# A change to a kernel

A Trainium2 kernel in Tile. Each change is traced through the code before it is run; then its result is given, and at the end why.

## The inputs

From the reference program:

~~~python
kernel_name = 'mk_gnn_preln_d2_gnn_r8_8cc54d'
~~~

The reference program's inputs, by name, type and shape:

~~~text
x: float32 [12500, 64]
src: int32 [212500]
dst: int32 [212500]
edge_attr_64: float32 [212500, 64]
L0_gnn_W1: float32 [64, 128]
L0_gnn_b1: float32 [128]
L0_gnn_W2: float32 [128, 64]
L0_gnn_b2: float32 [64]
L0_gnn_bn_gamma: float32 [64]
L0_gnn_bn_beta: float32 [64]
L1_gnn_W1: float32 [64, 64]
L1_gnn_b1: float32 [64]
L1_gnn_W2: float32 [64, 64]
L1_gnn_b2: float32 [64]
L1_gnn_ln_w: float32 [1]
L1_gnn_ln_b: float32 [1]
~~~

## The kernel

This version passes the check below. Parts that the changes do not touch are left out, as marked.

~~~python
from contextlib import ExitStack
import concourse.bass as bass
import concourse.tile as tile
from concourse import mybir
from concourse.masks import make_identity
from concourse._compat import with_exitstack
F32 = mybir.dt.float32
I32 = mybir.dt.int32
AF = mybir.ActivationFunctionType
ALU = mybir.AluOpType
AX = mybir.AxisListType
N, E, D, H = 12500, 212500, 64, 128
P, NB = 125, 100
NT = E // P
GW = 0.8
EPS = 1e-5
def row_bcast(v, n, p=P):
    return bass.AP(tensor=v.tensor, offset=v.offset, ap=[[0, p], [1, n]])
def blocks(a, w):
    return a.rearrange("(s p) w -> p s w", p=P)
@with_exitstack
def general_path(ctx, tc, x, src, dst, ea, w1, b1, w2, b2, gam, bet, c1, d1, c2, d2, lnw, lnb, out):
    nc = tc.nc
    const = ctx.enter_context(tc.tile_pool(name="g_const", bufs=1))
    big = ctx.enter_context(tc.tile_pool(name="g_big", bufs=1))
    work = ctx.enter_context(tc.tile_pool(name="g_work", bufs=2))
    psum = ctx.enter_context(tc.tile_pool(name="g_psum", bufs=1, space=bass.MemoryType.PSUM))
    dram = ctx.enter_context(tc.tile_pool(name="g_dram", bufs=1, space=bass.MemoryType.DRAM))
    ident = const.tile([128, 128], F32, name="g_ident")
    make_identity(nc, ident)
    ones = const.tile([P, P], F32, name="g_ones")
    nc.vector.memset(ones, 1.0)
    W1 = const.tile([D, H], F32, name="g_w1")
    nc.sync.dma_start(W1, w1)
    W2 = const.tile([H, D], F32, name="g_w2")
    nc.sync.dma_start(W2, w2)
    C1 = const.tile([D, D], F32, name="g_c1")
    nc.sync.dma_start(C1, c1)
    C2 = const.tile([D, D], F32, name="g_c2")
    nc.sync.dma_start(C2, c2)
    B1 = const.tile([H, 1], F32, name="g_b1")
    nc.sync.dma_start(B1, b1.rearrange("(p o) -> p o", o=1))
    B2 = const.tile([P, D], F32, name="g_b2")
    nc.sync.dma_start(B2, row_bcast(b2, D))
    GAM = const.tile([P, D], F32, name="g_gam")
    nc.sync.dma_start(GAM, row_bcast(gam, D))
    BET = const.tile([P, D], F32, name="g_bet")
    nc.sync.dma_start(BET, row_bcast(bet, D))
    D1 = const.tile([P, D], F32, name="g_d1")
    nc.sync.dma_start(D1, row_bcast(d1, D))
    D2 = const.tile([P, D], F32, name="g_d2")
    nc.sync.dma_start(D2, row_bcast(d2, D))
    LNW = const.tile([P, 1], F32, name="g_lnw")
    nc.sync.dma_start(LNW, row_bcast(lnw, 1))
    LNB = const.tile([P, 1], F32, name="g_lnb")
    nc.sync.dma_start(LNB, row_bcast(lnb, 1))
    table = dram.tile([N, D], F32, name="g_table")
    agg = dram.tile([N, D + 1], F32, name="g_agg")
    X = big.tile([P, NB, D], F32, name="g_x")
    Y = big.tile([P, NB, D], F32, name="g_y")
    T = big.tile([P, NB, D], F32, name="g_t")
    AG = big.tile([P, NB, D + 1], F32, name="g_ag")
    DIS = const.tile([P, NB], F32, name="g_dis")
    m = const.tile([P, NB], F32, name="g_m")
    v = const.tile([P, NB], F32, name="g_v")
    r = const.tile([P, NB], F32, name="g_r")
    s1 = const.tile([P, D], F32, name="g_s1")
    s2 = const.tile([P, D], F32, name="g_s2")
    q1 = const.tile([P, 1], F32, name="g_q1")
    q2 = const.tile([P, 1], F32, name="g_q2")
    nc.sync.dma_start(X, blocks(x, D))
    def wide(a):
        return a[:, :, None].to_broadcast([P, NB, D])
    def cols(a):
        return a[:, None, :].to_broadcast([P, NB, D])
    def inv_sqrt(o, a):
        nc.scalar.activation(o, a, AF.Sqrt)
        nc.vector.reciprocal(o, o)
    def ln_relu(o, a):
        nc.vector.tensor_reduce(m, a, AX.X, ALU.add)
        nc.vector.tensor_scalar(m, m, 1.0 / D, None, op0=ALU.mult)
        nc.vector.tensor_tensor(o, a, wide(m), ALU.subtract)
        nc.scalar.activation(T, o, AF.Square)
        nc.vector.tensor_reduce(v, T, AX.X, ALU.add)
        nc.vector.tensor_scalar(v, v, 1.0 / D, EPS, op0=ALU.mult, op1=ALU.add)
        inv_sqrt(r, v)
        nc.vector.tensor_tensor(o, o, wide(r), ALU.mult)
        nc.scalar.activation(o, o, AF.Relu)
    def propagate(with_ea):
# ... lines 90 to 92 left out
        with tc.For_i(0, NT, 1) as i:
            si = work.tile([P, 1], I32, name="g_si")
            nc.sync.dma_start(si, src[bass.ds(i * P, P)].rearrange("(p o) -> p o", o=1))
            di = work.tile([P, 1], I32, name="g_di")
            nc.sync.dma_start(di, dst[bass.ds(i * P, P)].rearrange("(p o) -> p o", o=1))
            msg = work.tile([P, D], F32, name="g_msg")
# ... lines 99 to 101 left out
            cur = work.tile([P, D + 1], F32, name="g_cur")
# ... lines 103 to 105 left out
            mx = work.tile([P, D + 1], F32, name="g_mx")
            nc.vector.memset(mx[:, D:], 1.0)
            if with_ea:
                et = work.tile([P, D], F32, name="g_et")
                nc.sync.dma_start(et, ea[bass.ds(i * P, P), :])
                nc.vector.tensor_add(mx[:, :D], msg, et)
            else:
                nc.vector.tensor_copy(mx[:, :D], msg)
            df = work.tile([P, 1], F32, name="g_df")
            nc.vector.tensor_copy(df, di)
            row = psum.tile([P, P], F32, name="g_row")
            nc.tensor.matmul(row, df.to_broadcast([P, P]), ident[:P, :P], start=True, stop=True)
            same = work.tile([P, P], F32, name="g_same")
            nc.vector.tensor_scalar(same, row, df, None, op0=ALU.is_equal)
            tot = psum.tile([P, D + 1], F32, name="g_tot")
            nc.tensor.matmul(tot, same, mx, start=True, stop=True)
            new = work.tile([P, D + 1], F32, name="g_new")
# ... lines 123 to 127 left out
    def linear(o, a, w, bias):
        for s in range(NB):
            pt = psum.tile([D, P], F32, name="g_pt")
            nc.tensor.transpose(pt, a[:, s, :], ident[:P, :P])
            at = work.tile([D, P], F32, name="g_at")
            nc.vector.tensor_copy(at, pt)
            po = psum.tile([P, D], F32, name="g_po")
            nc.tensor.matmul(po, at, w, start=True, stop=True)
            nc.vector.tensor_add(o[:, s, :], po, bias)
    def all_sum(o, a, n):
        ps = psum.tile([P, D], F32, name="g_ps")
        nc.tensor.matmul(ps[:, :n], ones, a, start=True, stop=True)
        nc.vector.tensor_copy(o, ps[:, :n])
# ... lines 141 to 144 left out
    for s in range(NB):
        pt = psum.tile([D, P], F32, name="g_pt")
        nc.tensor.transpose(pt, AG[:, s, :D], ident[:P, :P])
        at = work.tile([D, P], F32, name="g_at")
        nc.vector.tensor_copy(at, pt)
        pz = psum.tile([H, P], F32, name="g_pz")
        nc.tensor.matmul(pz, W1, at, start=True, stop=True)
        zt = work.tile([H, P], F32, name="g_zt")
        nc.scalar.activation(zt, pz, AF.Relu, bias=B1)
        po = psum.tile([P, D], F32, name="g_po")
# ... lines 155 to 170 left out
    for k, (w, bias) in enumerate(((C1, D1), (C2, D2))):
# ... lines 172 to 175 left out
        linear(Y, T, w, bias)
        nc.scalar.activation(Y, Y, AF.Relu, scale=(GW + (1.0 - GW)) if k == 0 else 1.0)
    nc.vector.tensor_reduce(q1, Y.rearrange("p s d -> p (s d)"), AX.X, ALU.add)
    all_sum(q1, q1, 1)
# ... lines 180 to 194 left out
G = 5
NG = N // G
WN = 250
NWIN = N // WN
GPW = WN // G
SPW = GPW // 2
CG = 100
NCH = NG // CG
BG = 10
SUB = 125
TS = 18
CAP = TS * 128
KT = TS // 2
BW = 40
BB = 10
SEG = 500
NSEG = E // SEG
HS = NB // 2
PC = 5
CK = 5
NCK = NB // CK
MAGIC = 12582912.0
YS = 1024.0
AS = 512.0
ACC = 92.0
N1, N2, N3 = 33, 39, 39
def band(w, t):
    return min(max(15 * (t // 2) - (22 if w == 2 * NWIN - 1 else 12), 0), SUB - BW)
def flat(v, n):
    return bass.AP(tensor=v.tensor, offset=v.offset, ap=[[1, n], [1, 1]])
class Steps:
    def __init__(self):
        self.now = 0
        self.due = {}
    def later(self, dt, fn, *args):
        self.due.setdefault(self.now + max(int(dt), 0), []).append((fn, args))
    def run(self):
        lst = self.due.get(self.now)
        while lst:
            fn, args = lst.pop(0)
            fn(*args)
    def tick(self):
        self.run()
        self.due.pop(self.now, None)
        self.now += 1
    def drain(self):
        while self.due:
            self.tick()
def fast_path(ctx, tc, bad, x, src, dst, ea, w1, b1, w2, b2, gam, bet, c1, d1, c2, d2, lnw, lnb, out):
    nc = tc.nc
    PS = bass.MemoryType.PSUM
    SP = [mybir.EngineType.SP]
    st = Steps()
    const = ctx.enter_context(tc.tile_pool(name="f_const", bufs=1))
    dram = ctx.enter_context(tc.tile_pool(name="f_dram", bufs=1, space=bass.MemoryType.DRAM))
    slot = ctx.enter_context(tc.tile_pool(name="f_slot", bufs=1))
    pbuild = ctx.enter_context(tc.tile_pool(name="f_pbuild", bufs=3, space=PS))
    pu = ctx.enter_context(tc.tile_pool(name="f_pu", bufs=3, space=PS))
    pm = ctx.enter_context(tc.tile_pool(name="f_pm", bufs=2, space=PS))
    live = {"mm": 0, "u": 0}
    def mm_tile():
        return pm.tile([128, 512], F32, name="f_mm")
    def with_mm(fn, *args):
        if live["mm"] >= 2:
            st.later(1, with_mm, fn, *args)
        else:
            live["mm"] += 1
            fn(*args)
    def free_mm():
        live["mm"] -= 1
    smp_i = const.tile([1, NSEG], I32, name="f_smp_i")
    nc.sync.dma_start(smp_i, dst.rearrange("(o k s) -> o k s", o=1, s=SEG)[:, :, 0])
    identf = const.tile([128, 128], F32, name="f_identf")
    make_identity(nc, identf)
    ident = const.tile([128, 128], F16, name="f_ident")
    nc.vector.tensor_copy(ident, identf)
    idents = const.tile([128, 128], F16, name="f_idents")
    nc.vector.tensor_scalar(idents, identf, 1.0 / AS, None, op0=ALU.mult)
    ones = const.tile([128, 128], F32, name="f_ones")
    nc.vector.memset(ones, 1.0)
    fl = const.tile([128, 8], F32, name="f_fl")
    nc.vector.memset(fl, 0.0)
    qb = const.tile([128, 1], F32, name="f_qb")
    nc.vector.memset(qb, -(SUB - 0.5) / WN)
    eps = const.tile([128, 1], F32, name="f_eps")
    nc.vector.memset(eps, EPS)
    rep = const.tile([128, WN, BG], F16, name="f_rep")
    ring = [const.tile([128, 255, BG], F16, name=f"f_ring{i}") for i in range(3)]
    for t in ring:
        nc.vector.memset(t[:, WN:, :], 1.0)
    thr = const.tile([128, NCH + 1], F32, name="f_thr")
    thh = const.tile([128, NCH + 1], F32, name="f_thh")
    shift = const.tile([128, 128], F32, name="f_shift")
    smp = const.tile([128, NSEG], F32, name="f_smp")
    off_all = const.tile([128, NCH + 1], F32, name="f_off")
    wst = const.tile([128, 1], I32, name="f_wst")
    wrow = const.tile([1, 128], I32, name="f_wrow")
    dis = const.tile([P, NB], F32, name="f_dis")
    dys = const.tile([P, NB], F32, name="f_dys")
    dyi = const.tile([P, NB], F32, name="f_dyi")
    dsg = const.tile([P, NB], F32, name="f_dsg")
    dsi = const.tile([P, NB], F32, name="f_dsi")
    bnd = const.tile([P, 1], F32, name="f_bnd")
    sig = const.tile([P, 1], F32, name="f_sig")
    ngs = 2 * (NWIN - min(N1, N2, N3))
    g0 = NWIN - ngs // 2
    srcs = const.tile([128, ngs, TS], I32, name="f_srcs")
    dva = const.tile([128, 2 * NWIN, TS], F16, name="f_dva")
    los = const.tile([128, BB + 1, TS], F32, name="f_los")
    nbs = const.tile([128, BB + 1, TS], F32, name="f_nbs")
    repb = const.tile([128, BW, TS], F16, name="f_repb")
    ea_sq = const.tile([D, NWIN], F32, name="f_ea_sq")
    marg = const.tile([128, WN], U16, name="f_marg")
    nc.vector.memset(marg, 0)
    jt = const.tile([128, G, CG], F16, name="f_jt")
    ones16 = const.tile([128, 1], F16, name="f_ones16")
    nc.vector.memset(ones16, 1.0)
    zrow = const.tile([1, WN], F16, name="f_zrow")
    nc.vector.memset(zrow, 0.0)
    st3 = const.tile([P, NWIN, 6], F32, name="f_st3")
    def stacked(w, n, name):
        t = const.tile([128, n], F32, name=name)
        nc.sync.dma_start(t[:D], w)
        nc.sync.dma_start(t[D:], w)
        return t
    def column(v, n, name):
        t = const.tile([n, 1], F32, name=name)
        nc.sync.dma_start(t, v.rearrange("(p o) -> p o", o=1))
        return t
    def rows(v, n, name):
        t = const.tile([P, n], F32, name=name)
        nc.sync.dma_start(t, row_bcast(v, n))
        return t
    htab = [dram.tile([N, 2 * D], F16, name=f"f_htab{i}") for i in range(3)]
    x1d = dram.tile([P, NB, D], F32, name="f_x1d")
    h2d = dram.tile([D, N], F32, name="f_h2d")
    degd = dram.tile([N], F32, name="f_degd")
    atd = [dram.tile([128, HS, WN], U16, name=f"f_atd{i}") for i in range(max(N1, N2, N3))]
    dst_seg = dst.rearrange("(k s) -> k s", s=SEG)
    src_blk, dst_blk = flat(src, E), flat(dst, E)
    xb = blocks(x, D)
    class Phase:
        pass
    ph = Phase()
    def open_work(tag, stack):
        en = stack.enter_context
        ph.work = en(tc.tile_pool(name=f"f_work{tag}", bufs=2, reuse_waits="tile"))
        ph.w4 = en(tc.tile_pool(name=f"f_w4{tag}", bufs=4, reuse_waits="tile"))
        ph.w3 = en(tc.tile_pool(name=f"f_w3{tag}", bufs=3, reuse_waits="tile"))
        ph.w1 = en(tc.tile_pool(name=f"f_w1{tag}", bufs=1, reuse_waits="tile"))
    def open_pool(stack, name, bufs, side="left"):
        return stack.enter_context(tc.tile_pool(name=name, bufs=bufs, side=side, reuse_waits="tile"))
    right = ExitStack()
    atp = open_pool(right, "f_at", 1, "right")
    ats = [atp.tile([128, HS + 1, WN], U16, name=f"f_at{i}") for i in range(2)]
    xs = []
    for k in range(2):
        t = ats[k][:P].rearrange("p s d -> p (s d)").bitcast(F32)
        xs.append(t[:, :HS * D].rearrange("p (s d) -> p s d", d=D))
        for a, b in ((0, 10), (10, 30), (30, HS)):
            nc.sync.dma_start(xs[k][:, a:b, :], xb[:, k * HS + a:k * HS + b, :])
    first = ExitStack()
    ph.sp = open_pool(first, "f_sp", 3, "right")
    ph.fw = open_pool(first, "f_fw", 2, "right")
    ph.f1 = open_pool(first, "f_f1", 1, "right")
    ph.f3 = open_pool(first, "f_f3", 3, "right")
    ph.msg = open_pool(first, "f_msg", 4, "right")
    ph.oh = open_pool(first, "f_oh", 3, "right")
    left = ExitStack()
    open_work("a", left)
    io_i = ph.w1.tile([128, WN], I32, name="f_io_i", tag="f_tmp")
    nc.gpsimd.iota(io_i, pattern=[[1, WN]], base=0, channel_multiplier=0)
    thr_i = ph.w1.tile([128, NCH + 1], I32, name="f_thr_i")
    nc.gpsimd.iota(thr_i[:, :NCH], pattern=[[CG * G, NCH]], base=0, channel_multiplier=G)
    nc.gpsimd.iota(thr_i[:, NCH:], pattern=[[0, 1]], base=0, channel_multiplier=SUB)
    dg_i = ph.w1.tile([128, 128], I32, name="f_dg_i")
    nc.gpsimd.iota(dg_i, pattern=[[-1, 128]], base=0, channel_multiplier=1)
    lo_i = ph.f1.tile([128, BB + 1, TS], I32, name="f_lo_i", tag="f_rows0")
    nc.gpsimd.iota(lo_i[:, :BB, :], pattern=[[0, BB], [15, KT], [0, 2]], base=-12, channel_multiplier=0)
    nc.gpsimd.iota(lo_i[:, BB, :], pattern=[[15, KT], [0, 2]], base=-22, channel_multiplier=0)
    nb_i = ph.f1.tile([128, BB + 1, TS], I32, name="f_nb_i", tag="f_rows1")
    nc.gpsimd.iota(nb_i, pattern=[[-SUB, BB + 1], [0, TS]], base=0, channel_multiplier=0)
    smp_r = smp_i.bitcast(F32)
    def samples():
        nc.vector.tensor_copy(smp_r, smp_i)
        ps = mm_tile()
        nc.tensor.matmul(ps[:, :NSEG], ones[:1, :], smp_r, start=True, stop=True)
        nc.scalar.copy(smp, ps[:, :NSEG])
    nc.vector.tensor_copy(thr, thr_i)
    nc.vector.tensor_scalar(thh, thr_i, -0.5, None, op0=ALU.add)
    def search1(col):
        jk = ph.f1.tile([128, SEG], F16, name="f_jk")
        n1 = ph.f1.tile([128, 1], F32, name="f_n1")
        nc.scalar.activation(jk[:, :NSEG], smp, AF.Sign, bias=thh[:, col:col + 1], scale=-1.0, accum_out=n1)
        rw = ph.f3.tile([128, 1], I32, name="f_rw")
        nc.vector.tensor_scalar(n1, n1, 0.5, 0.5 * NSEG - 1.0, op0=ALU.mult, op1=ALU.add)
        nc.vector.tensor_scalar(rw, n1, 0.0, None, op0=ALU.max)
        return rw
    def search2(rw):
        dr = ph.f1.tile([128, SEG], I32, name="f_dr")
        nc.gpsimd.indirect_dma_start(out=dr, out_offset=None, in_=dst_seg,
                                     in_offset=bass.IndirectOffsetOnAxis(ap=rw[:, :1], axis=0))
        return dr
    def search3(col, rw, dr, cap, sto):
        ct = ph.f1.tile([128, 1], F32, name="f_ct")
        jk = ph.f1.tile([128, SEG], F16, name="f_jk")
        nc.scalar.activation(jk, dr, AF.Sign, bias=thh[:, col:col + 1], scale=-1.0, accum_out=ct)
        nc.vector.tensor_scalar(ct, ct, 0.5, 0.5 * SEG, op0=ALU.mult, op1=ALU.add)
        off = off_all[:, col:col + 1]
        nc.vector.scalar_tensor_tensor(off, rw, float(SEG), ct, ALU.mult, ALU.add)
        nc.vector.tensor_scalar(sto, off, float(E - cap), None, op0=ALU.min)
    def wins_a():
        rw = search1(NCH)
        st.later(2, wins_b, rw)
    def wins_b(rw):
        st.later(2, wins_c, rw, search2(rw))
    def wins_c(rw, dr):
        search3(NCH, rw, dr, CAP, wst)
        nc.sync.dma_start(wrow, wst)
    nc.scalar.copy(rep, io_i[:, :, None].to_broadcast([128, WN, BG]))
    nc.scalar.copy(repb, io_i[:, :BW, None].to_broadcast([128, BW, TS]))
    nc.vector.tensor_scalar(los, lo_i, 0.0, float(SUB - BW), op0=ALU.max, op1=ALU.min)
    nc.vector.tensor_tensor(nbs, nb_i, los, ALU.subtract)
    nc.vector.tensor_copy(jt, io_i[:, :G, None].to_broadcast([128, G, CG]))
    nc.vector.tensor_scalar(shift, dg_i, 1.0, None, op0=ALU.is_equal)
    chunk = {}
    def lag(n, ch):
        return n if ch > 1 else (n + 1) // 2
    def chunk_a(ch):
        rw = search1(ch)
        st.later(lag(5, ch), chunk_b, ch, rw)
    def chunk_b(ch, rw):
        dr = search2(rw)
        st.later(lag(5, ch), chunk_c, ch, rw, dr)
    def chunk_c(ch, rw, dr):
        gs = ph.f1.tile([128, 1], I32, name="f_gst")
        search3(ch, rw, dr, 128, gs)
        st.later(lag(4, ch), chunk_d, ch, gs)
    def chunk_d(ch, gs):
        pair = []
        for nm, tab in (("f_gdi", dst_blk), ("f_gsi", src_blk))[:2 if 2 * ch < N2 else 1]:
            t = ph.f1.tile([128, 128], I32, name=nm)
            nc.gpsimd.indirect_dma_start(out=t, out_offset=None, in_=tab,
                                         in_offset=bass.IndirectOffsetOnAxis(ap=gs[:, :1], axis=0))
            pair.append(t)
        st.later(lag(6, ch), chunk_e, ch, *pair)
    def chunk_e(ch, di, si=None):
        r = di.bitcast(F32)
        nc.vector.tensor_scalar(r, di, thr[:, ch:ch + 1], None, op0=ALU.subtract)
        rc = ph.f1.tile([128, 128], F16, name="f_rc")
        nc.vector.tensor_scalar(rc, r, -0.5, 4.5, op0=ALU.max, op1=ALU.min)
        if si is None:
            st.later(lag(4, ch), with_mm, chunk_g, ch, rc)
            return
        sf = si.bitcast(F32)
        nc.scalar.copy(sf, si)
        q = ph.f1.tile([128, 128], F32, name="f_q")
        nc.scalar.activation(q, sf, AF.Identity, bias=qb, scale=1.0 / WN)
        st.later(lag(2, ch), chunk_f, ch, rc, sf, q)
    def chunk_f(ch, rc, sf, q):
        nc.vector.tensor_scalar(q, q, MAGIC, None, op0=ALU.add)
        nc.vector.tensor_scalar(q, q, -MAGIC, float(G), op0=ALU.add, op1=ALU.mult)
        nc.vector.scalar_tensor_tensor(sf, q, -float(WN // G), sf, ALU.mult, ALU.add)
        par = ph.f1.tile([128, 128], F16, name="f_par")
        nc.vector.tensor_scalar(par, sf, SUB - 0.5, None, op0=ALU.is_gt)
        v16 = ph.f1.tile([128, 128], F16, name="f_v16")
        nc.scalar.activation(v16, par, AF.Identity, bias=ones[:, :1], scale=255.0)
        c16 = ph.f1.tile([128, 128], F16, name="f_c16")
        nc.vector.tensor_tensor(c16, q, rc, ALU.add)
        b16 = ph.f1.tile([128, 128], F16, name="f_b16")
        nc.vector.scalar_tensor_tensor(b16, par, -float(SUB), sf, ALU.mult, ALU.add)
        st.later(lag(4, ch), with_mm, chunk_g, ch, rc, c16, b16, v16)
    def chunk_g(ch, *arrs):
        ps = mm_tile()
        n = len(arrs)
        for k, a in enumerate(arrs):
            nc.tensor.matmul(ps[:, k * CG:(k + 1) * CG], a[:CG], ident[:CG, :CG], start=True, stop=True)
        if 2 * ch + 1 < N1 or 2 * ch >= N2:
            t = ph.f3.tile([128, 4, CG], F16, name="f_cbv")
        else:
            t = const.tile([128, 4, CG], F16, name=f"f_cbv{ch}")
        nc.scalar.copy(t[:, :n], ps[:, :n * CG].rearrange("p (k g) -> p k g", k=n))
        chunk[ch] = t
        free_mm()
        st.later(lag(2, ch), chunk_h, ch, t)
    def chunk_h(ch, t):
        eq = ph.f1.tile([128, G, CG], F16, name="f_eq")
        nc.vector.tensor_tensor(eq, jt, t[:, 0:1, :].to_broadcast([128, G, CG]), ALU.is_equal)
        st.later(lag(2, ch), with_mm, chunk_i, ch, eq)
    def chunk_i(ch, eq):
        ps = mm_tile()
        nc.tensor.matmul(ps[:1, :G * CG], ones16, eq.rearrange("p j g -> p (j g)"), start=True, stop=True)
        dr = ph.f1.tile([1, CG, G], F32, name="f_degrow")
        nc.scalar.copy(dr.rearrange("p g j -> p j g"), ps[:1, :G * CG].rearrange("p (j g) -> p j g", j=G))
        free_mm()
        nc.scalar.dma_start(degd[ch * CG * G:(ch + 1) * CG * G].rearrange("(o n) -> o n", o=1),
                            dr.rearrange("p g j -> p (g j)"))
    CHUNK_LAG = 38
    def ln_a(xc, c, dest, scale, tab, inplace=False):
        m = ph.work.tile([P, CK], F32, name="f_m")
        nc.vector.tensor_reduce(m, xc, AX.X, ALU.add)
        nc.vector.tensor_scalar(m, m, 1.0 / D, None, op0=ALU.mult)
        cen = xc if inplace else ph.w4.tile([P, CK, D], F32, name="f_cen")
        nc.gpsimd.tensor_tensor(cen, xc, m[:, :, None].to_broadcast([P, CK, D]), ALU.subtract)
        sq = ph.work.tile([P, CK, D], F32, name="f_sq")
        nc.scalar.activation(sq, cen, AF.Square)
        st.later(2 if inplace else 1, ln_b, cen, sq, c, dest, scale, tab)
    def ln_b(cen, sq, c, dest, scale, tab):
        v = ph.work.tile([P, CK], F32, name="f_v")
        nc.vector.tensor_reduce(v, sq, AX.X, ALU.add)
        nc.scalar.activation(v, v, AF.Sqrt, bias=eps[:P], scale=1.0 / D)
        st.later(1, ln_c, cen, v, c, dest, scale, tab)
    def ln_c(cen, v, c, dest, scale, tab):
        nc.vector.reciprocal(v, v)
        if scale is None:
            nc.vector.tensor_scalar(v, v, AS, None, op0=ALU.mult)
        else:
            nc.vector.tensor_tensor(v, v, scale[:, c * CK:(c + 1) * CK], ALU.mult)
        nc.gpsimd.tensor_tensor(cen, cen, v[:, :, None].to_broadcast([P, CK, D]), ALU.mult)
        nc.scalar.activation(dest[:, c * CK:(c + 1) * CK, :D], cen, AF.Relu)
        st.later(1, ln_d, cen, c, dest, scale, tab)
    def ln_d(cen, c, dest, scale, tab):
        sl = slice(c * CK, (c + 1) * CK)
        nc.vector.scalar_tensor_tensor(dest[:, sl, D:], cen, 0.0, dest[:, sl, :D], ALU.max, ALU.subtract)
        rv = dest[:, sl, :]
        if scale is None:
            rv = ph.work.tile([P, CK, 2 * D], F16, name="f_rv")
            nc.scalar.mul(rv, dest[:, sl, :], 1.0 / AS)
        nc.sync.dma_start(tab.rearrange("(s p) w -> p s w", p=P)[:, sl, :], rv)
    A = slot.tile([P, NB, 2 * D], F16, name="f_h1", tag="slotA")
    loads = {}
    def win_start(w):
        return nc.values_load(wrow[0:1, w:w + 1], engines=SP, min_val=0, max_val=E - CAP)
    def load_rows(ws, with_src, gap):
        arrs = (dst, src) if with_src else (dst,)
        tiles = [ph.f1.tile([BB * KT, 256], I32, name=f"f_rows{k}") for k in range(len(arrs))]
        def row(i):
            r = win_start(ws[i])
            for t, a in zip(tiles, arrs):
                nc.sync.dma_start(t[KT * i:KT * (i + 1), :], a[bass.ds(r, CAP)].rearrange("(k c) -> k c", c=256))
        for i in range(len(ws)):
            st.later(gap * i, row, i)
        st.later(gap * (len(ws) - 1) + (8 if gap > 1 else 4), rows_conv, ws, tiles)
    def rows_conv(ws, tiles):
        for t in tiles:
            nc.scalar.copy(t[:KT * len(ws)].bitcast(F32), t[:KT * len(ws)])
        st.later(2, with_mm, rows_flip, ws, tiles)
    def rows_flip(ws, tiles):
        ps = mm_tile()
        n = KT * len(ws)
        for k, t in enumerate(tiles):
            v = t.bitcast(F32).rearrange("r (p j) -> r p j", j=2)
            for j in range(2):
                nc.tensor.transpose(ps[:, (2 * k + j) * n:(2 * k + j + 1) * n], v[:n, :, j], identf[:n, :n])
        st.later(2, rows_out, ws, len(tiles), ps)
    def rows_out(ws, cnt, ps):
        n, w0 = len(ws), ws[0]
        def view(k, a, b):
            return ps[:, 2 * k * KT * n:2 * (k + 1) * KT * n].rearrange(
                "p (j s k) -> p s k j", j=2, s=n)[:, a:b]
        def cut(t, a, b):
            return t[:, a:b, :].rearrange("p s (k j) -> p s k j", j=2)
        m = n - 1 if ws[-1] == 2 * NWIN - 1 else n
        if m:
            nc.vector.scalar_tensor_tensor(cut(dva, w0, w0 + m), view(0, 0, m), -float(SUB * w0), cut(nbs, 0, m),
# ... lines 560 to 566 left out
    def load_ea(w):
        r = win_start(w)
        et = ph.fw.tile([128, TS, D], F32, name="f_et")
        nc.sync.dma_start(et.rearrange("p (k j) d -> p k (j d)", j=2),
                          ea[bass.ds(r, CAP), :].rearrange("(k p j) d -> p k (j d)", p=128, j=2))
        loads[w] = et
    def hot(oh, w):
        nc.vector.tensor_tensor(oh, repb, dva[:, w:w + 1, :].to_broadcast([128, BW, TS]), ALU.is_equal)
    prepped = {}
    def prep(w, nxt):
        et = loads.pop(w)
        sp = ph.sp.tile([128, TS, 2 * D], F16, name="f_sp")
        nc.scalar.copy(sp[:, :KT, :D], et[:, :KT])
        oh = ph.oh.tile([128, BW, TS], F16, name="f_oh")
        hot(oh, w)
        prepped[w] = (sp, oh)
        def second():
            nc.scalar.copy(sp[:, KT:, :D], et[:, KT:])
        def third():
            nc.vector.tensor_tensor(sp[:, :, D:], et, sp[:, :, :D], ALU.subtract)
            if nxt is not None:
                load_ea(nxt)
        st.later(1, second)
        st.later(3, third)
    batches = {}
    def emit_batch(bt):
        win, i = divmod(bt, GPW // BG)
        cbv = chunk[win // 2]
        g = (win % 2) * GPW + i * BG
        ohb = ph.w3.tile([128, 128, BG], F16, name="f_ohb")
        nc.vector.tensor_tensor(ohb, rep[:, :128, :], cbv[:, 2:3, g:g + BG].to_broadcast([128, 128, BG]),
                                ALU.is_equal)
        nc.vector.tensor_tensor(ohb, ohb, cbv[:, 3:4, g:g + BG].to_broadcast([128, 128, BG]), ALU.mult)
        ohc = ring[bt % 3]
        nc.vector.tensor_tensor(ohc[:, :WN, :], rep, cbv[:, 1:2, g:g + BG].to_broadcast([128, WN, BG]),
                                ALU.is_equal)
        batches[bt] = (ohb, ohc)
    def build_pair(win, k, at, lim):
        bt, i = divmod(win * GPW + 2 * k, BG)
        if i == 0 and bt + 2 < lim:
            emit_batch(bt + 2)
        ohb, ohc = batches[bt]
        pt = pbuild.tile([128, 512], F32, name="f_bld")
        for q in range(2):
            nc.tensor.matmul(pt[:, 255 * q:255 * (q + 1)], ohb[:, :, i + q], ohc[:, :, i + q],
                             start=True, stop=True)
        nc.scalar.activation(
            at[:, :, 2 * G * k:2 * G * (k + 1)].rearrange("p s (q j) -> p q s j", q=2),
            pt[:, :510].rearrange("p (q s j) -> p q s j", q=2, j=G), AF.Copy)
        if k == SPW - 1:
            st.later(1, marginals, at)
            for p in range(PC):
                st.later(2 + 4 * p, store_at, win, p, at)
    def marginals(at):
        nc.vector.tensor_tensor(marg, marg, at[:, HS, :], ALU.bitwise_or)
    def piece(p):
        return slice(p * HS // PC, (p + 1) * HS // PC)
    def store_at(win, p, at):
        nc.scalar.dma_start(atd[win][:, piece(p), :], at[:, piece(p), :])
    def load_at(win, p, at):
        nc.sync.dma_start(at[:, piece(p), :], atd[win][:, piece(p), :])
    def dense(u, at, hs, ss, first, last):
        a8 = at.bitcast(F8).rearrange("p s (d k) -> p s d k", k=2)
        for s in ss:
            nc.tensor.matmul(u[:, :WN], hs[:, s, :], a8[:P, s // 2, :, s % 2], start=first, stop=last and s == ss[-1])
            first = False
    def self_loops(u, hs, win, idn, first, last):
        for h in range(2):
            nc.tensor.matmul(u[:, h * SUB:(h + 1) * SUB], hs[:, 2 * win + h, :], idn[:P, :P],
                             start=first and h == 0, stop=last and h == 1)
    def new_u():
        live["u"] += 1
        assert live["u"] <= 3
        t = pu.tile([128, 512], F32, name="f_u")
        return t
    def scatter(u, w, stat, oh, a, b, last=False):
        for j in range(a, b):
            o = w % 2 * SUB + band(w, j)
            nc.tensor.matmul(u[:, o:o + BW], stat[:, j, :], oh[:, :, j],
                             start=False, stop=last and j == b - 1)
    msgs = {}
    gq = []
    gcred = [0.0]
    def queue_gathers(wins, tab):
        for w in wins:
            for h in range(2):
                for j in range(TS):
                    gq.append((w, h, j, tab))
    def gather_some(rate, on_done):
        gcred[0] += rate
        while gcred[0] >= 1.0 and gq:
            gcred[0] -= 1.0
            w, h, j, tab = gq.pop(0)
            if j == 0:
                msgs[2 * w + h] = ph.msg.tile([128, TS, 2 * D], F16, name="f_msg")
            t = msgs[2 * w + h]
            nc.gpsimd.indirect_dma_start(
                out=t[:, j, :], out_offset=None, in_=tab[:, :],
                in_offset=bass.IndirectOffsetOnAxis(ap=srcs[:, 2 * (w - g0) + h, j:j + 1], axis=0))
            if on_done is not None and j == TS - 1:
                on_done(2 * w + h)
    W1S = stacked(w1, H, "f_w1")
    W2 = const.tile([H, D], F32, name="f_w2")
    nc.sync.dma_start(W2, w2)
    C1S = stacked(c1, D, "f_c1")
    C2S = stacked(c2, D, "f_c2")
    B1 = column(b1, H, "f_b1")
    GAM, BET, B2C = column(gam, D, "f_gam"), column(bet, D, "f_bet"), column(b2, D, "f_b2c")
    D1, D2 = rows(d1, D, "f_d1"), rows(d2, D, "f_d2")
    LNW, LNB = rows(lnw, 1, "f_lnw"), rows(lnb, 1, "f_lnb")
    ng1 = NWIN - N1
    rate1 = 2 * TS * ng1 / (25.0 * N1 - 5)
    SPREAD = 5
    jobs = []
    for d in range(N1):
        jobs += [(25 * d + 3, 2 * d), (25 * d + 13, 2 * d + 1)]
    for i in range(2 * ng1):
        jobs.append((int(TS * (i + 1) / rate1) - SPW + 4, 2 * N1 + i))
    jobs.sort()
    plan = []
    for i, (t, w) in enumerate(jobs):
        p = max(t - 8, -20)
        if i:
            p = max(p, plan[-1][0] + 4)
        if i >= 3:
            p = max(p, plan[i - 3][1] + SPREAD)
        m = max(t, p + 6)
        if w < 2 * N1:
            assert m + SPREAD <= 25 * (w // 2) + 24
        plan.append((p, m, w))
    order = [q[2] for q in plan]
    LEAD = NCK + 4 + SPW
    sets = []
    for lo, hi in ((0, 2 * N1), (2 * N1, 2 * NWIN)):
        while lo < hi:
            n = min(3 if lo in (0, 2 * N1) else BB, hi - lo)
            sets.append(list(range(lo, lo + n)))
            lo += n
    when = {w: p for p, m, w in plan}
    for i in range(2 * ng1):
        when[2 * N1 + i] = min(when[2 * N1 + i], int(TS * i / rate1) - SPW)
    sets.sort(key=lambda ws: when[ws[0]])
    t = 10 ** 6
    for ws in sets[:1:-1]:
        t = min(t - 2 * len(ws) - 1, LEAD + when[ws[0]] - 2 * len(ws) - 18)
        st.later(t, load_rows, ws, ws[0] >= 2 * N1, 2)
    st.later(9, load_rows, sets[0], sets[0][0] >= 2 * N1, 1)
    st.later(15, load_rows, sets[1], sets[1][0] >= 2 * N1, 1)
    assert t >= 23
    st.later(1, samples)
    st.later(2, wins_a)
    st.later(3, chunk_a, 0)
    st.later(12, chunk_a, 1)
    st.later(12, load_ea, order[0])
    st.later(13, load_ea, order[1])
    for c in range(NCK):
        st.run()
        k, o = divmod(c * CK, HS)
        ln_a(xs[k][:, o:o + CK, :], c, A, None, htab[0], True)
        st.tick()
    for _ in range(4):
        st.tick()
    def mlp_a(win, u):
        us = ph.work.tile([128, WN], F32, name="f_us")
        nc.scalar.copy(us, u[:, :WN])
        nc.vector.tensor_reduce(ea_sq[:, win:win + 1], u[:D, 256:256 + D], AX.X, ALU.max)
        live["u"] -= 1
        st.later(2, with_mm, mlp_b, win, us)
    def mlp_b(win, us):
        pz = mm_tile()
        nc.tensor.matmul(pz[:, :WN], W1S, us, start=True, stop=True)
        st.later(1, mlp_c, win, pz)
    def mlp_c(win, pz):
        zs = ph.work.tile([128, WN], F32, name="f_zs")
        nc.scalar.activation(zs, pz[:, :WN], AF.Relu, bias=B1)
        free_mm()
        st.later(2, with_mm, mlp_d, win, zs)
    st1 = ph.w1.tile([D, NWIN, 6], F32, name="f_st1", tag="f_tmp")
    def mlp_d(win, zs):
        pn = mm_tile()
        nc.tensor.matmul(pn[:D, :WN], W2, zs, start=True, stop=True)
        st.later(1, mlp_e, win, pn)
    def mlp_e(win, pn):
        ht = ph.work.tile([D, WN], F32, name="f_ht")
        nc.scalar.activation(ht, pn[:D, :WN], AF.Identity, bias=B2C)
        free_mm()
        st.later(2, mlp_f, win, ht)
    def mlp_f(win, ht):
        nc.vector.bn_stats(st1[:, win, :], ht)
        nc.sync.dma_start(h2d[:, win * WN:(win + 1) * WN], ht)
    t_base = st.now + SPW
    us = {}
    def scatter1(w):
        win, h = divmod(w, 2)
        sp, oh = prepped[w]
        m = msgs.pop(w, None)
        if m is not None and h == 0:
            us[win] = new_u()
            nc.tensor.matmul(us[win][:, :WN], ident[:1, :], zrow, start=True, stop=False)
        u = us[win]
        for i in range(SPREAD):
            def go(i=i):
                a, b = i * TS // SPREAD, (i + 1) * TS // SPREAD
                if m is not None:
                    scatter(u, w, m, oh, a, b)
                for j in range(a, b):
                    nc.tensor.matmul(u[:D, 256:256 + D], sp[:, j, :D], sp[:, j, :D], start=False, stop=False)
                scatter(u, w, sp, oh, a, b, last=m is not None and h == 1 and i == SPREAD - 1)
            st.later(i, go)
        if m is not None and h == 1:
            st.later(SPREAD + 1, mlp_a, win, u)
    def at_step(t, fn, *args):
        assert t >= st.now
        st.due.setdefault(t, []).append((fn, args))
    for j, (p, m, w) in enumerate(plan):
        at_step(t_base + p, prep, w, order[j + 2] if j + 2 < len(order) else None)
        at_step(t_base + m, scatter1, w)
    need = (N1 + 1) // 2
    for ch in range(2, need):
        at_step(t_base + max(50 * ch - 30 - CHUNK_LAG, -22), chunk_a, ch)
    for i, ch in enumerate(range(need, NCH)):
        k = 3 + i * (need - 5) // (NCH - need)
        at_step(t_base + 50 * k - 5 - CHUNK_LAG, chunk_a, ch)
    queue_gathers(range(N1, NWIN), htab[0])
    nb1 = N1 * (GPW // BG)
    emit_batch(0)
    emit_batch(1)
    for k in range(SPW):
        if k > 2:
            gather_some(rate1, None)
        st.run()
        build_pair(0, k, ats[0], nb1)
        st.tick()
    for d in range(N1):
        u = us[d] = new_u()
        at = ats[d % 2]
        for k in range(SPW):
            gather_some(rate1, None)
            st.run()
            if d + 1 < N1:
                build_pair(d + 1, k, ats[(d + 1) % 2], nb1)
            dense(u, at, A, list(range(4 * k, 4 * k + 4)), k == 0, k == SPW - 1)
            st.tick()
        st.later(1, mlp_a, d, u)
    while gq:
        gather_some(rate1, None)
        st.tick()
    st.drain()
    first.close()
    dgr = ph.w1.tile([NB, P], F32, name="f_dgr")
    nc.sync.dma_start(dgr, degd.rearrange("(s b) -> s b", b=P))
    mv = const.tile([D, 2], F32, name="f_mv")
    nc.vector.bn_aggr(mv, st1.rearrange("p w k -> p (w k)"))
    ac = const.tile([D, 2], F32, name="f_ac")
    nc.scalar.activation(ac[:, 0:1], mv[:, 1:2], AF.Sqrt, bias=eps[:D], scale=1.0)
    nc.vector.reciprocal(ac[:, 0:1], ac[:, 0:1])
    nc.vector.tensor_tensor(ac[:, 0:1], ac[:, 0:1], GAM, ALU.mult)
    nc.vector.tensor_tensor(mv[:, 0:1], mv[:, 0:1], ac[:, 0:1], ALU.mult)
    nc.vector.tensor_tensor(ac[:, 1:2], BET, mv[:, 0:1], ALU.subtract)
    ps = mm_tile()
    nc.tensor.transpose(ps[:P, :NB], dgr, identf[:NB, :NB])
    nc.vector.tensor_scalar(dis, ps[:P, :NB], 1.0, None, op0=ALU.add)
    nc.scalar.activation(dis, dis, AF.Sqrt)
    nc.vector.reciprocal(dis, dis)
    nc.vector.tensor_scalar(dys, dis, YS, None, op0=ALU.mult)
    A = slot.tile([P, NB, 2 * D], F16, name="f_h2", tag="slotA")
    at2 = open_pool(right, "f_at2", 1, "right")
    ats.append(at2.tile([128, HS + 1, WN], U16, name="f_at2"))
# ... lines 835 to 838 left out
    def tr_load(c):
        hc = trh.tile([D, CK * P], F32, name="f_hc")
        nc.sync.dma_start(hc, h2d[:, c * CK * P:(c + 1) * CK * P])
        xc = trx.tile([P, CK, D], F32, name="f_xt")
        nc.sync.dma_start(xc, xb[:, c * CK:(c + 1) * CK, :])
        st.later(2, with_mm, tr_front, c, xc, hc)
    def tr_front(c, xc, hc):
        nc.scalar.activation(hc, hc, AF.Identity, bias=ac[:, 1:2], scale=ac[:, 0:1])
        ps = mm_tile()
        for b in range(CK):
            nc.tensor.transpose(ps[:P, b * D:(b + 1) * D], hc[:, b * P:(b + 1) * P], identf[:D, :D])
        st.later(1, tr_mid, c, xc, ps)
    def tr_mid(c, xc, ps):
        nc.vector.tensor_tensor(xc, xc, ps[:P, :CK * D].rearrange("p (s d) -> p s d", d=D), ALU.add)
        free_mm()
        ln_a(xc, c, A, dys, htab[1])
        st.later(1, tr_store, c, xc)
        st.later(4, ready.extend, list(range(c * CK, (c + 1) * CK)))
    def tr_store(c, xc):
        nc.scalar.dma_start(x1d[:, c * CK:(c + 1) * CK, :], xc)
    def conv_a(win, u, ws, fin):
        us = ph.work.tile([128, WN], F32, name="f_us")
        nc.scalar.copy(us, u[:, :WN])
        live["u"] -= 1
        st.later(3, with_mm, conv_b, win, us, ws, fin)
    def conv_b(win, us, ws, fin):
        pc = mm_tile()
        nc.tensor.matmul(pc[:D, :WN], ws, us, start=True, stop=True)
        st.later(2, conv_c, win, pc, fin)
    def conv_c(win, pc, fin):
        ct = ph.work.tile([D, WN], F32, name="f_ctv")
        nc.scalar.copy(ct, pc[:D, :WN])
        free_mm()
        st.later(3, with_mm, conv_d, win, ct, fin)
    def conv_d(win, ct, fin):
        pt = mm_tile()
        for h in range(2):
            nc.tensor.transpose(pt[:P, h * D:(h + 1) * D], ct[:, h * SUB:(h + 1) * SUB], identf[:D, :D])
        st.later(2, fin, win, pt)
    def affine(win, pt, sc, bb):
        t = ph.work.tile([P, 2, D], F32, name="f_t")
        for h in range(2):
            s = 2 * win + h
            nc.vector.scalar_tensor_tensor(t[:, h, :], pt[:P, h * D:(h + 1) * D], sc[:, s:s + 1], bb,
                                           ALU.mult, ALU.add)
        free_mm()
        return t
    def fin2(win, pt):
        t = affine(win, pt, dyi, D1)
        sl = slice(2 * win, 2 * win + 2)
        for h in range(2):
            s = 2 * win + h
            nc.vector.tensor_scalar(t[:, h, :], t[:, h, :], 0.0, dsg[:, s:s + 1], op0=ALU.max, op1=ALU.mult)
        nc.scalar.copy(B[:, sl, :D], t)
        nc.vector.tensor_tensor(B[:, sl, D:], t, B[:, sl, :D], ALU.subtract)
        done2.append(win)
        st.later(3, store3, sl)
    def store3(sl):
        nc.sync.dma_start(htab3[:, sl, :], B[:, sl, :])
    def fin3(win, pt):
        if not Z:
            Z.append(slot.tile([P, NB, D], F32, name="f_z", tag="slotA"))
        t = affine(win, pt, dsi, D2)
        sl = slice(2 * win, 2 * win + 2)
        nc.scalar.activation(Z[0][:, sl, :], t, AF.Relu)
        nc.vector.bn_stats(st3[:, win, :], Z[0][:, sl, :].rearrange("p s d -> p (s d)"))
    done2 = []
    Z = []
    perm = [(N1 - 2) % 2, (N1 - 1) % 2, 2]
    class Layer:
        def __init__(self, hs, tab, n, seq, todo, ws, fin, pos0, resident):
            self.hs, self.tab, self.n, self.seq, self.todo = hs, tab, n, seq, set(todo)
            self.ws, self.fin, self.pos0 = ws, fin, pos0
            self.cur = 0
            self.left = [list(range(NB)) for _ in seq]
            self.us = {}
            self.loaded = {i: PC for i in range(resident)}
            self.built = {}
            self.gu = {}
            self.tick = 0
        def at(self, i):
            return ats[perm[(self.pos0 + i) % 3]]
        def usable(self, i):
            if i >= len(self.seq):
                return False
            w = self.seq[i]
            return self.built.get(w, 0) == SPW if w in self.todo else self.loaded.get(i, 0) == PC
        def load_piece(self, i):
            if i < len(self.seq) and self.seq[i] not in self.todo and self.loaded.get(i, 0) < PC:
                p = self.loaded.get(i, 0)
                load_at(self.seq[i], p, self.at(i))
                self.loaded[i] = p + 1
        def emit(self, i, s):
            if i not in self.us:
                self.us[i] = new_u()
            first = len(self.left[i]) == NB
            self.left[i].remove(s)
            dense(self.us[i], self.at(i), self.hs, [s], first, False)
            if not self.left[i]:
                w = self.seq[i]
                self_loops(self.us[i], self.hs, w, idents, False, True)
                st.later(2, conv_a, w, self.us.pop(i), self.ws, self.fin)
        def step(self, budget, avail, width=1):
            i = self.cur
            if i < len(self.seq):
                if self.tick % 5 == 0:
                    self.load_piece(i + 2)
                nx = self.seq[i + 1] if i + 1 < len(self.seq) else None
                if nx in self.todo and self.built.get(nx, 0) < SPW:
                    k = self.built.get(nx, 0)
# ... lines 949 to 968 left out
        def gathered(self, w):
            win, h = divmod(w, 2)
            m = msgs.pop(w)
            oh = ph.oh.tile([128, BW, TS], F16, name="f_ohb2")
            hot(oh, w)
            def go(i):
                if i == 0 and h == 0:
                    self.gu[win] = new_u()
                    self_loops(self.gu[win], self.hs, win, ident, True, False)
                scatter(self.gu[win], w, m, oh, i * TS // 6, (i + 1) * TS // 6, last=h == 1 and i == 5)
                if i == 5 and h == 1:
                    u = self.gu.pop(win)
                    st.later(2, conv_a, win, u, self.ws, self.fin)
            for i in range(6):
                st.later(10 + i, go, i)
    seq2 = [N1 - 2, N1 - 1]
    plain = list(range(N1 - 2))
    todo2 = list(range(N1, N2))
    for k, w in enumerate(plain):
        seq2.append(w)
        if todo2 and (k + 1) * (N2 - N1 + 1) // len(plain) > N2 - N1 - len(todo2):
            seq2.append(todo2.pop(0))
    seq2 += todo2
    L2 = Layer(A, htab[1], N2, seq2, range(N1, N2), C1S, fin2, 0, 2)
    L2.loaded[2] = 0
    for c in range(NCK + 8):
# ... lines 995 to 1002 left out
    ph.msg = open_pool(left, "f_msgb", 4)
    ph.oh = open_pool(left, "f_ohp", 2)
    slot2 = open_pool(right, "f_slot2", 1, "right")
    B = slot2.tile([P, NB, 2 * D], F16, name="f_h3")
    htab3 = htab[2].rearrange("(s p) w -> p s w", p=P)
    cab = ph.w1.tile([D, D], F32, name="f_cab")
# ... lines 1009 to 1011 left out
    dab = ph.w1.tile([P, D], F32, name="f_dab")
# ... lines 1013 to 1017 left out
    for t, n, s in ((dyi, N2, None), (dsi, N3, bnd)):
        for sl, f in ((slice(0, 2 * n), AS), (slice(2 * n, NB), 1.0)):
            if s is None:
                nc.vector.tensor_scalar(t[:, sl], dis[:, sl], f / YS, None, op0=ALU.mult)
            else:
                nc.vector.tensor_scalar(t[:, sl], dis[:, sl], s, f, op0=ALU.mult, op1=ALU.mult)
    nc.vector.tensor_scalar(dsg, dis, sig, GW + (1.0 - GW), op0=ALU.mult, op1=ALU.mult)
# ... lines 1025 to 1039 left out
    def flags():
# ... lines 1041 to 1045 left out
        nxo = const.tile([128, NCH + 1], F32, name="f_nxo")
# ... lines 1047 to 1049 left out
        lim = const.tile([128, 6], F32, name="f_lim")
# ... lines 1051 to 1053 left out
        lmx = const.tile([128, 1], F32, name="f_lmx")
# ... lines 1055 to 1059 left out
    SC = 170
    def sorted_check(c):
        dt = ph.w1.tile([P, SC + 1], I32, name="f_srt")
        rowsd = dst.rearrange("(p k) -> p k", k=E // P)
        nc.sync.dma_start(dt[:, :SC], rowsd[:, c * SC:c * SC + SC])
        if (c + 1) * SC < E // P:
            nc.sync.dma_start(dt[:, SC:], rowsd[:, (c + 1) * SC:(c + 1) * SC + 1])
        else:
            nc.sync.dma_start(dt[:P - 1, SC:], rowsd[1:, 0:1])
            nc.sync.dma_start(dt[P - 1:, SC:], rowsd[P - 1:, E // P - 1:])
        st.later(8, sorted_diff, dt)
    def sorted_diff(dt):
        df = ph.w1.tile([P, SC], F32, name="f_srd")
        nc.vector.tensor_tensor(df, dt[:, :SC], dt[:, 1:], ALU.subtract)
        mg = ph.w1.tile([P, 1], F32, name="f_srm")
        nc.vector.tensor_reduce(mg, df, AX.X, ALU.max)
        nc.vector.tensor_tensor(fl[:P, 3:4], fl[:P, 3:4], mg, ALU.max)
    def band_check(a):
        n = min(BB, 2 * NWIN - a)
        y = ph.w1.tile([128, BB, TS], F32, name="f_by")
        z = ph.w1.tile([128, BB, TS], F32, name="f_bz")
        mg = ph.w1.tile([128, 1], F32, name="f_bm")
        for p, q, lo in ((0, n, los), (n - 1, n, los[:, BB - n + 1:, :])) if a + n == 2 * NWIN else ((0, n, los),):
            nc.vector.tensor_tensor(y[:, p:q], dva[:, a + p:a + q, :], lo[:, p:q], ALU.add)
            nc.vector.tensor_scalar(y[:, p:q], y[:, p:q], 0.0, SUB - 1.0, op0=ALU.max, op1=ALU.min)
# ... lines 1085 to 1095 left out
    while L3.cur < len(seq3):
        if gq:
            gather_some(rate3 if started else 1.0, L3.gathered if started else L2.gathered)
        elif not started and len(done2) == NWIN:
            st.later(4, lambda: None)
# ... lines 1101 to 1103 left out
        b3 = [2 * w + h for w in done2 for h in range(2)]
        L3.step(4, b3, 2 if len(done2) < NWIN else 1)
        if L3.cur == len(seq3) - 1 and not x1s:
            for k in range(2):
# ... lines 1108 to 1115 left out
    Z = Z[0]
    fm = const.tile([P, 2], F32, name="f_fm")
# ... lines 1118 to 1120 left out
    tot = const.tile([P, 2], F32, name="f_tot")
    nc.vector.tensor_scalar(tot, ps[:P, :2], 1.0 / P, None, op0=ALU.mult)
    dm = const.tile([P, 1], F32, name="f_dm")
# ... lines 1124 to 1127 left out
    va = const.tile([P, 1], F32, name="f_va")
# ... lines 1129 to 1132 left out
    cc = const.tile([P, 1], F32, name="f_cc")
# ... lines 1134 to 1136 left out
    FC = 10
# ... lines 1138 to 1145 left out
def program(tc, *args):
    nc = tc.nc
    with tc.tile_pool(name="f_flag", bufs=1) as fp:
        bad = fp.tile([1, 1], I32, name="f_bad")
        with ExitStack() as ctx, tc.manual_schedule():
            fast_path(ctx, tc, bad, *args)
        rv = nc.values_load(bad[0:1, 0:1], min_val=0, max_val=128)
        with tc.If(rv != 0):
            general_path(tc, *args)
_INS = ['x', 'src', 'dst', 'edge_attr_64', 'L0_gnn_W1', 'L0_gnn_b1', 'L0_gnn_W2', 'L0_gnn_b2',
        'L0_gnn_bn_gamma', 'L0_gnn_bn_beta', 'L1_gnn_W1', 'L1_gnn_b1', 'L1_gnn_W2', 'L1_gnn_b2',
        'L1_gnn_ln_w', 'L1_gnn_ln_b']
def kernel(**inputs):
# ... lines 1159 to 1163 left out
    for name in _INS:
        a = _np.ascontiguousarray(inputs[name])
        arrays[f"in_{name}_dram"] = a
        args.append(nc.dram_tensor(f"in_{name}_dram", a.shape, mybir.dt.from_np(a.dtype), kind="ExternalInput").ap())
    args.append(nc.dram_tensor("out_0_dram", (N, D), F32, kind="ExternalOutput").ap())
# ... lines 1169 to 1173 left out
~~~

## The check

Each version is built for the chip and then run in the instruction-level simulator with its race detector on. The run must end, and the outputs must be finite and agree with the reference within bounds. A version can fail by a data race, a semaphore race, a deadlock, NaN or inf, wrong values, a read of memory that it has not written, or a refusal by the build. The simulator fills memory that was never written with NaN and refuses most reads of bytes that still belong to an earlier tile. Tile gives a tile its slot at its first write; tiles of one tag take their slots in the order in which the code first writes them, while other ready work may be reordered; a deadlock over slots is found when the kernel is built.

## Change 1, to the kernel above

~~~diff
--- before.py
+++ after.py
@@ -407,7 +407,7 @@
         rw = search1(NCH)
         st.later(2, wins_b, rw)
     def wins_b(rw):
-        st.later(2, wins_c, rw, search2(rw))
+        st.later(5, wins_c, rw, search2(rw))
     def wins_c(rw, dr):
         search3(NCH, rw, dr, CAP, wst)
         nc.sync.dma_start(wrow, wst)
@@ -425,7 +425,7 @@
         st.later(lag(5, ch), chunk_b, ch, rw)
     def chunk_b(ch, rw):
         dr = search2(rw)
-        st.later(lag(5, ch), chunk_c, ch, rw, dr)
+        st.later(5, chunk_c, ch, rw, dr)
     def chunk_c(ch, rw, dr):
         gs = ph.f1.tile([128, 1], I32, name="f_gst")
         search3(ch, rw, dr, 128, gs)
@@ -437,7 +437,7 @@
             nc.gpsimd.indirect_dma_start(out=t, out_offset=None, in_=tab,
                                          in_offset=bass.IndirectOffsetOnAxis(ap=gs[:, :1], axis=0))
             pair.append(t)
-        st.later(lag(6, ch), chunk_e, ch, *pair)
+        st.later(6 if ch > 1 else 5, chunk_e, ch, *pair)
     def chunk_e(ch, di, si=None):
         r = di.bitcast(F32)
         nc.vector.tensor_scalar(r, di, thr[:, ch:ch + 1], None, op0=ALU.subtract)
@@ -710,15 +710,15 @@
     for ws in sets[:1:-1]:
         t = min(t - 2 * len(ws) - 1, LEAD + when[ws[0]] - 2 * len(ws) - 18)
         st.later(t, load_rows, ws, ws[0] >= 2 * N1, 2)
-    st.later(9, load_rows, sets[0], sets[0][0] >= 2 * N1, 1)
-    st.later(15, load_rows, sets[1], sets[1][0] >= 2 * N1, 1)
+    st.later(11, load_rows, sets[0], sets[0][0] >= 2 * N1, 1)
+    st.later(16, load_rows, sets[1], sets[1][0] >= 2 * N1, 1)
     assert t >= 23
     st.later(1, samples)
     st.later(2, wins_a)
     st.later(3, chunk_a, 0)
     st.later(12, chunk_a, 1)
-    st.later(12, load_ea, order[0])
-    st.later(13, load_ea, order[1])
+    st.later(14, load_ea, order[0])
+    st.later(15, load_ea, order[1])
     for c in range(NCK):
         st.run()
         k, o = divmod(c * CK, HS)
~~~

### Trace

1. The diff, hunk by hunk.
 - `wins_b`: `wins_c` follows after 5 steps, not 2. It reads the `f_dr` tile and writes `wst`, then `wrow`.
 - `chunk_b`: `chunk_c` comes 5 steps later for every chunk (`lag(5, ch)` gave 3 for chunks 0 and 1). Tags `f_dr`, `f_rw`.
 - `chunk_d`: `chunk_e` comes 5 steps later for chunks 0 and 1 (was 3), still 6 otherwise. Tags `f_gdi`, `f_gsi`.
 - `load_rows` of `sets[0]` moves 9 to 11, and of `sets[1]` 15 to 16. Tags `f_rows0`, `f_rows1`, one slot each.
 - The first two `load_ea` calls move 12 to 14 and 13 to 15.

2. Startup clock. The `NCK` loop starts with `now` = 0, and NCK = 100/5 = 20. Each trip does `st.run()`, `ln_a(c)`, `st.tick()`; four more ticks follow. `wins_a` runs at 2 and `wins_b` at 4, so `wins_c` was at 6 and is now at 9. `chunk_a(0)` runs at 3 and `chunk_b(0)` at 3 + 3 = 6 in both versions. `chunk_c(0)` moves from 9 to 11.

3. Is `wrow` still written before its first read? `nc.sync.dma_start(wrow, wst)` is emitted at 9. The first `win_start` is at 11 from `load_rows(sets[0])`, and the `load_ea` calls follow at 14 and 15. Both the write and the register loads name `wrow`, so Tile tracks that dependency. This closes.

4. Is `chunk[0]` ready for `emit_batch(0)`? Chunk 0 now runs a 3, b 6, c 11, d 13, e 18, f 19, g 21. `emit_batch(0)` is called when `now` is 24, so `chunk[0]` exists unless `with_mm` delays it by three steps or more. Chunk 1 runs a 12, b 15, c 20, d 22, e 27, f 28, g 30. Its first use is batch 10 (GPW // BG = 5 batches a window), emitted when batch 8 starts, after step 49. That closes.

5. `f_gst`, `f_gdi` and `f_gsi` have one slot each. Chunk 0's `gs` is last used at 13, and chunk 1 writes its own at 20. Chunk 0's `si` bits are last read in `chunk_f` at 19, and chunk 1 gathers at 22. No overlap.

6. `f_rows0`: `sets[0]` has three windows, loaded at 11, 12 and 13. `rows_conv` comes at 11 + 2 + 4 = 17 and `rows_flip` at 19. `sets[1]` first writes the same slot at 16, so the SP queue can stall there until the PE transposes of step 19. Does that close a loop? The flip needs the ACT copies of step 17. Before those, the `f_rv` write of step 16 (two slots) needs only the store of 14, which precedes the stalled load on SP. ACT might stall at step 19, but its conversion is past by then. PE has no earlier operation in those steps that needs SP. The stall resolves.

7. `f_dr` comes from `ph.f1`, opened with one slot. Its writes are `nc.gpsimd.indirect_dma_start(out=dr, ...)` in `search2`. Its read is `nc.scalar.activation(jk, dr, AF.Sign, ...)` in `search3`. The first tile is written at 4 by `wins_b`. The second is first written at 6 by `chunk_b(0)`. The first tile's read is now at 9, so the second write is emitted three steps before the last reader of the slot's earlier tile.

8. Was it already so before the change? At step 3 `chunk_b` is appended to `due[6]`; at step 4 `wins_b` appends `wins_c` there. So `chunk_b` came first, with `wins_c` directly behind it, and `ln_b(4)` was appended only afterwards by `ln_a(4)`. The gather on GpSimd had to wait for the Sign on ACT, but nothing on ACT between the two needed a later GpSimd result. That wait could always end.

9. What stands between them now? After `chunk_b(0)` the program still emits, in step 6, `ln_c(3)` with `nc.gpsimd.tensor_tensor(cen, cen, ...)` then `nc.scalar.activation(dest..., cen, AF.Relu)`, where `ln_b` of c = 3 ran at 5. It also emits `ln_a(6)`: `nc.gpsimd.tensor_tensor(cen, xc, ...)`, then `nc.scalar.activation(sq, cen, AF.Square)`. Steps 7 and 8 add the same for the next chunks. All these ACT instructions stand before the Sign of `wins_c` at 9.

10. Follow the waits with each engine's emission order kept.
 - GpSimd: the gather of `chunk_b(0)` waits for the release of the first `f_dr`, hence for the Sign in `wins_c`.
 - ACT: that Sign stands behind Relu(3) and Square(6).
 - Square(6) needs `cen` from the GpSimd subtraction of `ln_a(6)`.
 - That subtraction stands behind the gather in GpSimd's queue.
 The Trainium skill states that ScalarE and GpSimd queues are strict FIFO, so neither engine can pass its blocked head once this order is issued. The cycle is closed.

11. Could the scheduler move the subtractions ahead of the stalled gather? `program` runs `fast_path` under `tc.manual_schedule()`, and `fast_path` times these emissions with `Steps`, which points to the written order being kept on each engine. Were ready work reordered here, the subtraction could slip ahead and the cycle would vanish; the printed lines do not define that call, so some doubt remains.

12. The next `f_dr` reuse: `chunk_b(1)` writes at 15, after `chunk_c(0)` at 11, so no further loop arises there. `f_rw` has three slots for two overlapping lives, and `f_jk`, `f_n1` and `f_ct` are each used within ordered calls. The moved `load_ea` tiles (two `f_fw` slots) are consumed by `prep` from t_base - 20 = 29 on. None of these fail.

13. Weighing: every race suspicion closes because Tile orders the accesses. One fault stands: the second `f_dr` write at step 6 waits for a read moved to step 9, with GpSimd-to-ACT work emitted between them. It does not depend on timing if each engine keeps its written order, and it would be found as a slot deadlock when the kernel is built. The forecast is a deadlock, with the residual doubt resting on how `manual_schedule` orders ready work.

Verdict before the run: it deadlocks (chance of passing: 22 in 100).

### Result

The version deadlocked.

~~~text
DeadlockException: Deadlock detected!
Tile f_dr_354 (needed by I-357, InstDMACopy from kernel.py::395) is waiting for a slot of tag 'f_dr' (without tag= or offset=, a tile's tag is its name) of pool 'f_f1' (bufs=1); all of that tag's slots are held by f_dr_316.
Tile f_v_375 (needed by I-376, InstTensorReduce from kernel.py::504) is waiting for a slot of tag 'f_v' (without tag= or offset=, a tile's tag is its name) of pool 'f_worka' (bufs=2); all of that tag's slots are held by f_v_337, f_v_358.
If the tiles on a line above must be live at the same time, raise bufs= for their tag or give some of them another tag.
  line 1169, in kernel: with tile.TileContext(nc) as tc:
~~~

## Trying a fix

Steps 7 to 10 found this fault. `f_dr_354` is the step 6 gather's tile; `f_dr_316` awaits the Sign at step 9. The `f_v` line follows: multiplications that release `f_v_337` and `f_v_358` queue behind that gather. The Sign must return to step 6; more slots would cost space.

~~~diff
--- before.py
+++ after.py
@@ -408,5 +408,5 @@
         st.later(2, wins_b, rw)
     def wins_b(rw):
-        st.later(5, wins_c, rw, search2(rw))
+        st.later(2, wins_c, rw, search2(rw))
     def wins_c(rw, dr):
         search3(NCH, rw, dr, CAP, wst)
~~~

`wins_c` again runs at step 6 directly behind `chunk_b(0)`, so no LayerNorm work separates the stalled gather from the Sign that frees its slot. The other six moved timings stay. The main remaining risk is the `f_rows0` stall on SP from step 16: the conversion at 17 needs only stores and loads already issued, so the transposes at 19 should release it. No space is added, and a pass is likely. Chance of passing: 86 in 100.

The patched version passed the check.

The run confirms that with `wins_c` at step 6 the kernel passes with the other six moved timings; it was not run on a chip. The patch cures the fault for the check and gives up the longer wait between the window gather and its Sign. "The Sign must return to step 6" is too strong: a second `f_dr` slot, or another tag for that gather, would also break the cycle.

## Why change 1 failed

The case turns on the slot rule: where a tag has one slot, the next tile's first write waits for the last use of the earlier tile. Under a kept order, that wait ends only if neither that last use nor anything ahead of it on its engine needs, directly or through other engines, the waiting write or work behind it. Before the change `wins_c` ran directly after `chunk_b(0)`, so the Sign stood ahead of that step's Relu and Square on ACT.

On a chip. The build stops while the instructions are being ordered, so no program exists and nothing reaches a chip.

The trace in hindsight. The forecast was right. Step 10 decided it, on steps 7 to 9. The held `f_v` slots, the message's second line, were not traced; they follow from the blocked GpSimd queue.

Step 12 is false in "consumed by `prep` from t_base - 20 = 29 on". The first job has t = 3, so p = max(3 - 8, -20) = -5; with t_base = 24 + 25 = 49 the first `prep` is at 44. Its conclusion stands.

Step 11's doubt about `manual_schedule` is settled in outcome: no reordering freed the gather. Step 6's reading, that the SP stall from step 16 resolves, agrees with the patched version's pass, since that version keeps both moved `load_rows` calls.

To carry over. When a change delays the last use of a tile, find the first write that needs its slot (with one slot, the next tile's under that tag) and list every instruction emitted between that write and the moved use. If one behind the write on its engine feeds, directly or through other engines, the moved use or work ahead of it on its own engine, the slot wait cannot end under a kept order.
